# A change to a kernel

A Trainium2 kernel in raw Bass. Each change is traced through the code before it is run; then its result is given, and at the end why.

## The inputs

From the reference program:

~~~python
kernel_name = 'mk_decoder_postln_d1_seqx_r8_4ee709'
~~~

The reference program's inputs, by name, type and shape:

~~~text
x: float32 [2, 256, 128]
ctx_1024: float32 [2, 512, 128]
L0_attn_router_w: float32 [1, 128]
L0_attn_router_b: float32 [1]
L0_attn_wq: float32 [256, 128]
L0_attn_wk: float32 [256, 128]
L0_attn_wv: float32 [256, 128]
L0_xattn_Wq: float32 [16, 128, 8]
L0_xattn_bq: float32 [16, 8]
L0_xattn_Wk: float32 [16, 128, 8]
L0_xattn_bk: float32 [16, 8]
L0_xattn_Wv: float32 [16, 128, 8]
L0_xattn_bv: float32 [16, 8]
L0_xattn_Wo: float32 [128, 128]
L0_xattn_bo: float32 [128]
L0_ffn_Wg_s: float32 [256, 128]
L0_ffn_Wu_s: float32 [256, 128]
L0_ffn_Wd_s: float32 [128, 256]
L0_ffn_Wg: float32 [8, 256, 128]
L0_ffn_Wu: float32 [8, 256, 128]
L0_ffn_Wd: float32 [8, 128, 256]
L0_ffn_Wr: float32 [8, 128]
L0_ffn_rb: float32 [8]
~~~

## The kernel

This version passes the check below. Parts that the changes do not touch are left out, as marked.

~~~python
import numpy as np
import concourse.bass as bass
from concourse import mybir
from contextlib import ExitStack
F32 = mybir.dt.float32
F32R = mybir.dt.float32r
ALU = mybir.AluOpType
ACT = mybir.ActivationFunctionType
AX = mybir.AxisListType
P = 128
B, T, S, D = 2, 256, 512, 128
H, DH = 16, 8
INNER, EXPERTS = 256, 8
FFNS = EXPERTS + 1
TT, SC, IC = T // P, S // P, INNER // P
KEEP = T // 2
EPS = 1e-5
SCALE = 1.0 / float(np.sqrt(DH))
TINY = 1.2e-38
SETS = 4
I_OF = (0, 2, 1, 3)
BAND = 32
MAX_HI, MAX_LO = 24, 25
STEPS_ATT = B * H
UNITS = B * H
E_LAG = 7
PV_LAG = 8
E_BANKS = 3
FIRST_EXPERT = UNITS + PV_LAG
EARLY_UP = (FIRST_EXPERT - 4, FIRST_EXPERT - 2)
STEPS = FIRST_EXPERT + B * FFNS
def max_step(g):
    return 6 if g == 0 else 4 * g + 5
SIDE = {0: (("k0", 1),), 1: (("k0", 2), ("q0", 1)), 2: (("k1", 0), ("q0", 2)), 3: (("k0", 3), ("q0", 3)), 4: (("k1", 1),),
        5: (("x1T", 1), ("k1", 2)), 6: (("q1", 0), ("k1", 3)), 8: (("q1s", 0),), 9: (("q1s", 1),)}
CHAIN = ("oT", "hT", "attn", "x2T", "router")
CHAIN_AT = ((28, 30, 32, 34, 35), tuple(FIRST_EXPERT + f for f in (1, 2, 3, 5, 6)))
def e_ring():
    slots = []
    for n in range(FIRST_EXPERT):
        if 0 <= n - E_LAG < UNITS:
            slots += [("half", n - E_LAG, 0), ("half", n - E_LAG, 1)]
        slots += SIDE.get(n, ())
        slots += [("max", g) for g in range(B * SETS) if max_step(g) == n]
        slots += [(kind, 0) for kind, at in zip(CHAIN, CHAIN_AT[0]) if at == n]
    return slots
SLOTS = e_ring()
SLOT_OF = {item: i for i, item in enumerate(SLOTS)}
BY_ACT = ("half", "max", "k0", "q0", "k1", "x1T", "q1s")
def taken_by_act(item):
    return sum(before[0] in BY_ACT for before in SLOTS[:SLOT_OF[item] + 1])
def decoder_layer(nc, x_rows, x_flip, row_router, ctx_t, wq_bq, wk_bk, wv, wo_wr, bv_bo_br, w_gate, w_up, w_down, out):
    ctx = ExitStack()
    with ctx:
        def sb(name, shape, dt=F32):
            return ctx.enter_context(nc.sbuf_tensor(name, shape, dt))
        def sem(name):
            return ctx.enter_context(nc.semaphore(name))
        x_sb = sb("x_sb", [P, B * TT, D])
# ... lines 60 to 74 left out
        wg_hi, wg_lo, wu_hi, wu_lo = (sb(n, [P, FFNS, INNER], F32R) for n in ("wg_hi", "wg_lo", "wu_hi", "wu_lo"))
# ... lines 76 to 79 left out
        all_one = sb("all_one", [P, T])
# ... lines 81 to 93 left out
        stats_2 = sb("stats_2", [P, 2 * TT, 6])
        moments_2 = sb("moments_2", [P, 2, TT, 2])
# ... lines 96 to 109 left out
        v_aug = sb("v_aug", [P, B, SC, H, 32])
# ... lines 111 to 119 left out
        x2t_hi, x2t_lo = sb("x2t_hi", [P, B, T], F32R), sb("x2t_lo", [P, B, T], F32R)
# ... lines 121 to 132 left out
        hidden = ctx_sb[:, :].rearrange("p (f c t) -> p f c t", f=2, c=IC)
        out_sb = x1
        ring = [ctx.enter_context(nc.psum_tensor(f"ring{i}", [P, 2, 512], F32)) for i in range(2)]
        e_bank = [ctx.enter_context(nc.psum_tensor(f"e_bank{i}", [P, 512], F32)) for i in range(E_BANKS)]
        o_bank = ctx.enter_context(nc.psum_tensor("o_bank", [P, 512], F32))
        k_bank = (ring[1][:, 0, :], ring[1][:, 1, :])
        v_bank = (ring[0][:, 0, :], ring[0][:, 1, :])
        rank_bank = (e_bank[0], o_bank)
        x1T_bank, q_first, q_bank = e_bank[2], e_bank[0][:, 0:T], e_bank[1][:, 0:T]
        g_bank, u_bank = (ring[0][:, 0, :], ring[1][:, 0, :]), (ring[0][:, 1, :], ring[1][:, 1, :])
        down_bank = (e_bank[0], e_bank[1])
        ld = {n: sem("ld_" + n) for n in ("row", "x0", "x1", "flip0", "flip1", "ctx0", "ctx1", "wk", "wv", "wq", "wo",
                                          "bias", "bv", "wg", "wu", "wd")}
        ident_ready, later_ready, sel_ready, one_rows_ready, ident_r_ready, wide_blank, ones_ready = (
            sem(n) for n in ("ident_ready", "later_ready", "sel_ready", "one_rows_ready", "ident_r_ready", "wide_blank",
                             "ones_ready"))
        earlier8_ready = sem("earlier8_ready")
        v_zero = sem("v_zero")
        rw_dots, rw_ready, rw_rows, ready_to_warm, rank_done = (
            sem(n) for n in ("rw_dots", "rw_ready", "rw_rows", "ready_to_warm", "rank_done"))
        rstd_2_ready, band_zero, q_first_ready = sem("rstd_2_ready"), sem("band_zero"), sem("q_first_ready")
        v_full, v_ready = sem("v_full"), sem("v_ready")
        k_full, k_hi_ready, k_lo_ready, k_sel_full, k_band_ready = (
            sem(n) for n in ("k_full", "k_hi_ready", "k_lo_ready", "k_sel_full", "k_band_ready"))
# ... lines 157 to 168 left out
        x2_ready, x2t_ready, x2t_hi_ready, x2t_split, logits_ready, e_neg_ready = (
            sem(n) for n in ("x2_ready", "x2t_ready", "x2t_hi_ready", "x2t_split", "logits_ready", "e_neg_ready"))
        w_lo = sem("w_lo")
        g_full, u_full, y_full = sem("g_full"), sem("u_full"), sem("y_full")
        tanh_done, silu_done, hidden_ready, y_free = (sem(n) for n in ("tanh_done", "silu_done", "hidden_ready", "y_free"))
# ... lines 174 to 184 left out
        block = ctx.enter_context(nc.Block())
        @block.sync
        def _(sp):
            def load(name, dst, src):
                sp.dma_start(dst, src).then_inc(ld[name], 16)
            load("row", row_sb[:, :], row_router.to_broadcast([P, D + 1]))
            load("x0", x_sb[:, 0:TT, :], x_rows[:, 0:TT, :])
            load("flip0", flip_sb[:, 0:TT, :], x_flip[:, 0:TT, :])
            load("wq", wqb_sb[:, :], wq_bq)
            load("x1", x_sb[:, TT:, :], x_rows[:, TT:, :])
            load("flip1", flip_sb[:, TT:, :], x_flip[:, TT:, :])
            load("wg", wg_sb[:, :, :], w_gate)
            load("wu", wu_sb[:, :, :], w_up)
            load("wd", wd_sb[:, :, :, :], w_down)
            out_v = out.rearrange("b (t p) d -> p (b t) d", p=P)
            for b in range(B):
                sp.wait_ge(out_ready, b + 1)
                sp.dma_start(out_v[:, TT * b:TT * b + TT, :], out_sb[:, TT * b:TT * b + TT, :]).then_inc(stored, 16)
            sp.wait_ge(stored, 16 * B)
        @block.gpsimd
        def _(pool):
            steps = [0]
            def link(ins):
                steps[0] += 1
                ins.then_inc(pool_step, 1)
                pool.wait_ge(pool_step, steps[0])
# ... lines 211 to 222 left out
            twice = ident_hk.unsqueeze(2).to_broadcast([P, H, 2, DH])
            nc.gpsimd.tensor_copy(sel_k_hi[:, :, 0:4:2, :], twice).then_inc(sel_ready, 1)
            nc.gpsimd.tensor_copy(sel_lo[:, 2 * DH:].rearrange("p (h r) -> p h r", h=H)[:, :, 0:DH], ident_hk).then_inc(sel_ready, 1)
            nc.gpsimd.tensor_copy(sel_q_hi[:, :, 0:2, :], twice).then_inc(sel_ready, 1)
            def power(k, lo, n=TT):
                pool.wait_ge(var_ready, k + 1)
                return nc.gpsimd.tensor_tensor(rstd[:, lo:lo + n], var_eps[:, lo:lo + n], neg_half[:, 0:n], ALU.pow)
# ... lines 230 to 249 left out
            def split_weights(i):
# ... lines 251 to 254 left out
                link(nc.gpsimd.tensor_copy(hi[:, e, :], w[:, e, :]))
                nc.gpsimd.tensor_tensor(lo[:, e, :], w[:, e, :], hi[:, e, :].bitcast(F32), ALU.subtract).then_inc(w_lo, 1)
            def max_parts(g):
                hi, lo = max_wide[:, g % 2, :, :, MAX_HI], max_wide[:, g % 2, :, :, MAX_LO]
# ... lines 259 to 263 left out
                link(nc.gpsimd.tensor_copy(hi, neg_max[:, g, :, :]))
                nc.gpsimd.tensor_tensor(lo, neg_max[:, g, :, :], hi.bitcast(F32), ALU.subtract).then_inc(parts_ready, 1)
            done = 0
            for g in range(B * SETS):
# ... lines 268 to 287 left out
                x2_b = x2[:, TT * b:TT * b + TT, :].rearrange("p t d -> p (t d)")
                nc.gpsimd.tensor_tensor(x2_b, x2_b, scaled[:, m % 2, :], ALU.add).then_inc(added, 1)
        @block.scalar
        def _(act):
            def load(name, dst, src):
                act.dma_start(dst, src).then_inc(ld[name], 16)
            load("wk", wkb_sb[:, :], wk_bk)
            load("ctx0", ctx_sb[:, 0:S], ctx_t[:, 0:S])
            load("ctx1", ctx_sb[:, S:2 * S], ctx_t[:, S:2 * S])
            load("wv", wv_sb[:, :], wv)
            load("bias", bias_sb[:, :], bv_bo_br[:, D:].to_broadcast([P, D + EXPERTS]))
            load("bv", bv_sb[:, :], bv_bo_br[:, 0:D].rearrange("o (p u) -> (o p) u", u=1))
            load("wo", wor_sb[:, :], wo_wr)
            act.wait_ge(ready_to_warm, 1)
            nc.scalar.activation(warm[:, :], warm[:, :], ACT.Exp)
            def v_ones(b):
                act.wait_ge(v_zero, b + 1)
                for a in range(2):
                    nc.scalar.copy(v_aug[:, b, :, 8 * a:8 * a + 8, 16 + DH * a:16 + DH * (a + 1)],
                                   all_one[:, 0:H // 2 * DH].rearrange("p (h k) -> p h k", k=DH).unsqueeze(1).to_broadcast(
                                       [P, SC, H // 2, DH]))
            def first_band_weights():
                act.wait_ge(ld["wq"], 16)
                act.wait_ge(band_zero, 2)
                act.wait_ge(ident_ready, 1)
                nc.scalar.copy(wq_band[:, :, 0:3, :], wq_sb.rearrange("p (k h) -> p h k", h=H)[:, 0:4, :].unsqueeze(2).to_broadcast(
                    [P, 4, 3, DH])).then_inc(q_first_ready, 1)
                nc.scalar.activation(bq_band[:, :, 0:3, :], ident[:, :].rearrange("p (k h) -> p h k", h=H)[:, 0:4, :].unsqueeze(
                    2).to_broadcast([P, 4, 3, DH]), ACT.Copy, scale=bq_sb).then_inc(q_first_ready, 1)
            def k_hi_of(b):
                act.wait_ge(k_full, b + 1)
                nc.scalar.activation(k_hi[:, b, :], k_bank[b], ACT.Identity, bias=bk_sb).then_inc(k_hi_ready, 1)
            def filled(item):
                act.wait_ge(slot_full, SLOT_OF[item] + 1)
                return slot_bank(item)
            def band_of(b, s, src):
                return nc.scalar.activation(k_band[:, b, s, :], src, ACT.Identity, bias=one_rows[:, :])
            def k_band_of(s):
                act.wait_ge(k_sel_full, s + 1)
                band_of(0, s, o_bank[:, :]).then_inc(k_band_ready, 1)
            def v_of(b):
                act.wait_ge(v_full, b + 1)
                v = v_bank[b].rearrange("p (c a h k) -> p c a h k", c=SC, a=2, k=DH)
                nc.scalar.copy(v_aug[:, b, :, 0:8, 0:DH], v[:, :, 0, :, :])
                nc.scalar.copy(v_aug[:, b, :, 8:16, DH:2 * DH], v[:, :, 1, :, :]).then_inc(v_ready, 1)
            def q_first_hi():
                act.wait_ge(q_full, 1)
                nc.scalar.copy(q_band[:, 0, 0, :], q_first).then_inc(q_first_ready, 1)
            def spread_weights():
                act.wait_ge(rw_dots, 1)
                for t in range(TT, 2 * TT):
                    last = nc.scalar.activation(rw_wide[:, t, :], all_one[:, 0:P], ACT.Copy, scale=rw[:, t:t + 1])
                last.then_inc(rw_ready, 1)
            def copy_x1t(b):
                if b == 0:
                    act.wait_ge(x1T_full, 1)
                    nc.scalar.copy(x1t[:, 0, :], x1T_bank[:, 0:T]).then_inc(x1t_ready, 1)
                else:
                    nc.scalar.copy(x1t[:, 1, :], filled(("x1T", 1))[:, 0:T]).then_inc(slot_act, 1)
            def q_hi_of(b):
                if b == 0:
                    act.wait_ge(q_full, 2)
                    src = q_bank
                else:
                    src = filled(("q1", 0))
                nc.scalar.activation(q_hi[:, b, :], src[:, 0:T], ACT.Identity, bias=bq_sb).then_inc(q_hi_ready, 1)
            def normalize_x1():
                act.wait_ge(shift_ready, 1)
                for t in range(TT):
                    last = nc.scalar.activation(x1[:, TT + t, :], pre_ln[:, TT + t, :], ACT.Identity, bias=shift[:, t:t + 1],
                                                scale=rstd[:, TT + t:TT + t + 1])
                last.then_inc(x1_ready, 1)
            def empty(item):
                kind, i = item
                src = filled(item)
                if kind in ("k0", "k1"):
                    band_of(int(kind == "k1"), i, src[:, :]).then_inc(slot_act, 1)
                elif kind == "q0":
                    nc.scalar.copy(q_band[:, 0, i, :], src[:, 0:T]).then_inc(slot_act, 1)
                elif kind == "q1s":
                    nc.scalar.copy(q_band[:, 1, 2 * i:2 * i + 2, :].rearrange("p s t -> p (s t)"), src[:, :]).then_inc(slot_act, 1)
            def q_max_of(g):
                src = filled(("max", g))
                if g >= 2:
                    act.wait_ge(slot_full, SLOT_OF[("half", 4 * g - 5, 1)] + 1)
                nc.scalar.copy(q_max[:, g % 2, :], src[:, 0:T]).then_inc(slot_act, 1)
            def exps(u):
                w, jp = u // 2, u % 2
                if w >= 3 and jp == 0:
                    act.wait_ge(pv_done, w - 2)
                for half in range(2):
                    src = filled(("half", u, half))
                    nc.scalar.activation(probs[:, w % 3, 2 * jp + half, :, :], src[:, :].rearrange("p (c t) -> p c t", c=2),
                                         ACT.Exp, scale=SCALE).then_inc(slot_act, 1)
            def copy_o(pair):
                act.wait_ge(pv_done, 4 * (pair + 1))
                if pair >= 2:
                    act.wait_ge(slot_full, SLOT_OF[("oT", 0)] + 1)
                nc.scalar.copy(o_sb[:, pair % 2, :], o_bank[:, 0:T]).then_inc(o_moved, 1)
            def copy_ht():
                act.wait_ge(chain_full, 2)
                nc.scalar.activation(ht[:, :], e_bank[2][:, 0:T], ACT.Identity, bias=bv_sb[:, :]).then_inc(ht_ready, 1)
            def copy_x2t():
                act.wait_ge(chain_full, 4)
                nc.scalar.copy(x2t[:, 1, :], e_bank[2][:, 0:T]).then_inc(x2t_ready, 1)
                nc.scalar.copy(x2t_hi[:, 1, :], e_bank[2][:, 0:T]).then_inc(x2t_hi_ready, 1)
            def exp_logits(b):
                act.wait_ge(logits_ready, b + 1)
                nc.scalar.activation(e_neg[:, :, :], logits[:, :, :], ACT.Exp, scale=-1.0).then_inc(e_neg_ready, 1)
            def tanh_of(f):
                act.wait_ge(g_full, f + 1)
                if f >= 2:
                    act.wait_ge(silu_done, f - 1)
                nc.scalar.activation(tanh_sb[:, f % 2, :], g_bank[f % 2], ACT.Tanh, scale=0.5).then_inc(tanh_done, 1)
            def scale_rows(f):
                b, e = divmod(f, FFNS)
                if e == FFNS - 1:
                    return
                act.wait_ge(y_full, f + 1)
                m, y = f - b, down_bank[f % 2]
                if m >= 2:
                    act.wait_ge(added, m - 1)
                if e == 0:
                    nc.scalar.activation(scaled[:, m % 2, :], y[:, 0:TT * D], ACT.Copy, scale=0.5).then_inc(scaled_ready, 1)
                else:
                    if e == 1:
                        act.wait_ge(weights_ready, b + 1)
                    for t in range(TT):
                        last = nc.scalar.activation(scaled[:, m % 2, D * t:D * t + D], y[:, D * t:D * t + D],
                                                    ACT.Copy, scale=weight[:, b, t, e - 1:e])
                    last.then_inc(scaled_ready, 1)
            first_band_weights()
            v_ones(0)
            v_ones(1)
            k_hi_of(0)
            k_hi_of(1)
            v_of(0)
            copy_x1t(0)
            v_of(1)
            q_first_hi()
            act.wait_ge(one_rows_ready, 1)
            k_band_of(0)
            q_hi_of(0)
            for n in range(FIRST_EXPERT):
                if n in (17, 25, 33):
                    copy_o((n - 17) // 8)
                if 0 <= n - E_LAG < UNITS:
                    exps(n - E_LAG)
                for item in SIDE.get(n, ()):
                    if item[0] == "x1T":
                        copy_x1t(1)
                    elif item[0] == "q1":
                        q_hi_of(1)
                    else:
                        empty(item)
                if n == 0:
                    spread_weights()
                if n == 4:
                    normalize_x1()
                for g in range(B * SETS):
                    if n == max_step(g):
                        q_max_of(g)
            exp_logits(0)
            tanh_of(0)
            copy_o(3)
            tanh_of(1)
            for f in range(B * FFNS):
                n = FIRST_EXPERT + f
                if f and f + 1 < B * FFNS:
                    tanh_of(f + 1)
# ... lines 458 to 466 left out
        def _(dve):
            steps = [0]
            def link(ins):
                steps[0] += 1
                ins.then_inc(dve_step, 1)
                dve.wait_ge(dve_step, steps[0])
            def statistics_of(src, lo):
                for t in range(lo, lo + TT):
                    last = nc.vector.bn_stats(stats[:, t, :], src[:, t, :])
                link(last)
            def variance_of(lo, neg=False):
                for t in range(lo, lo + TT):
                    last = nc.vector.bn_aggr(moments[:, t, :], stats[:, t, :])
                link(last)
                if neg:
                    nc.vector.tensor_scalar(neg_mean[:, :], moments[:, lo:lo + TT, 0], -1.0, None, ALU.mult)
                nc.vector.tensor_scalar(var_eps[:, lo:lo + TT], moments[:, lo:lo + TT, 1], EPS, None,
                                        ALU.add).then_inc(var_ready, 1)
            def normalize(dst, src, lo, k, signal):
                dve.wait_ge(rstd_ready, k + 1)
                for t in range(lo, lo + TT):
                    last = nc.vector.tensor_scalar(dst[:, t, :], src[:, t, :], moments[:, t, 0:1], rstd[:, t:t + 1],
                                                   ALU.subtract, ALU.mult)
                last.then_inc(signal, 1)
            nc.vector.memset(warm[:, :], 0.0).then_inc(ready_to_warm, 1)
            nc.vector.memset(all_one[:, :], 1.0).then_inc(ones_ready, 1)
            for b in range(B):
                nc.vector.memset(v_aug[:, b, :, :, :], 0.0).then_inc(v_zero, 1)
            for tile in (wq_band, bq_band):
                nc.vector.memset(tile[:, :, :, :], 0.0).then_inc(band_zero, 1)
            dve.wait_ge(ident_ready, 1)
            band_rows = ident[:, :].rearrange("p (j r) -> p j r", r=BAND)
            nc.vector.tensor_reduce(one_rows[:, :], band_rows[:, :, MAX_HI:], AX.XY, ALU.add).then_inc(one_rows_ready, 1)
            link(nc.vector.tensor_reduce(neg_lo[:, :], band_rows[:, :, 2 * DH:3 * DH], AX.XY, ALU.add, negate=True))
            def row_dots(b):
                dve.wait_ge(ld[f"x{b}"], 16)
                lo = TT * b
                if b == 0:
                    dve.wait_ge(ld["row"], 16)
                for t in range(lo, lo + TT):
                    last = nc.vector.tensor_tensor_reduce(junk[:, t - lo, 0:D], x_sb[:, t, :], rw_w, 1.0, rw_b, ALU.mult,
                                                          ALU.add, rw[:, t:t + 1])
                return last
            def rank_rows(b):
                lo = TT * b
                if b == 0:
                    dve.wait_ge(later_ready, 1)
                dve.wait_ge(rw_rows, b + 1)
                for t in range(TT):
                    last = nc.vector.scalar_tensor_tensor(out=junk[:, t, :], in0=rank_bank[b][:, 0:T],
                                                          scalar=rw[:, lo + t:lo + t + 1], in1=later[:, t, :], op0=ALU.subtract,
                                                          op1=ALU.is_gt, accum_out=rank[:, lo + t:lo + t + 1])
                last.then_inc(rank_done, 1)
            def kept_rows(b):
                lo = TT * b
                dve.wait_ge(rank_done, b + 1)
                link(nc.vector.tensor_scalar(kept[:, lo:lo + TT], rank[:, lo:lo + TT], KEEP - 0.5, None, ALU.is_lt))
            def residual_1(b):
                dve.wait_ge(ld[f"flip{b}"], 16)
                for t in range(TT * b, TT * b + TT):
                    last = nc.vector.scalar_tensor_tensor(out=pre_ln[:, t, :], in0=flip_sb[:, t, :], scalar=kept[:, t:t + 1],
                                                          in1=x_sb[:, t, :], op0=ALU.mult, op1=ALU.add)
                link(last)
# ... lines 530 to 534 left out
            def q_lo_of(b):
                dve.wait_ge(q_hi_ready, b + 1)
                src = q_bank if b == 0 else slot_bank(("q1", 0))
                nc.vector.scalar_tensor_tensor(out=q_lo[:, b, :], in0=src[:, 0:T], scalar=bq_sb,
                                               in1=q_hi[:, b, :].bitcast(F32), op0=ALU.add,
                                               op1=ALU.subtract).then_inc(q_lo_ready, 1)
            def q_first_band():
                dve.wait_ge(q_first_ready, 3)
                nc.vector.scalar_tensor_tensor(out=q_band[:, 0, 0, :], in0=q_band[:, 0, 0, :].bitcast(F32), scalar=neg_lo[:, :],
                                               in1=q_first, op0=ALU.mult, op1=ALU.add).then_inc(q_band_ready, 1)
            dve.wait_ge(ld["x0"], 16)
            for t in range(TT):
                last = nc.vector.bn_stats(stats_2[:, t, :], x_sb[:, t, :])
            link(row_dots(0))
            for t in range(TT):
                last = nc.vector.tensor_scalar(rw_wide[:, t, :], all_one[:, 0:P], rw[:, t:t + 1], None, ALU.mult)
            last.then_inc(rw_ready, 1)
            dve.wait_ge(ld["flip0"], 16)
            link(nc.vector.tensor_tensor(x_sum[:, :, :], x_sb[:, 0:TT, :], flip_sb[:, 0:TT, :], ALU.add))
            for t in range(TT):
                last = nc.vector.bn_stats(stats_2[:, TT + t, :], x_sum[:, t, :])
            link(last)
            for i in range(2):
                for t in range(TT):
                    last = nc.vector.bn_aggr(moments_2[:, i, t, :], stats_2[:, TT * i + t, :])
            link(last)
            nc.vector.tensor_scalar(var_eps_2[:, :, :], moments_2[:, :, :, 1], EPS, None, ALU.add).then_inc(var_ready, 1)
            rank_rows(0)
            dve.wait_ge(rstd_2_ready, 1)
            nc.vector.tensor_copy(moments_2[:, :, :, 1], var_eps_2[:, :, :])
            kept_rows(0)
# ... lines 566 to 578 left out
            def chain_src(kind, b):
                if b == 0:
                    dve.wait_ge(slot_full, SLOT_OF[(kind, 0)] + 1)
                else:
                    dve.wait_ge(chain_full, CHAIN.index(kind) + 1)
                return chain_bank(kind, b)
            def divide(b):
                src = chain_src("oT", b)[:, :].rearrange("p (t q x) -> p t q x", t=TT, x=32)
                link(nc.vector.reciprocal(inv_den[:, :, :, :], src[:, :, :, 16:32:8].rearrange("p t q a -> p t a q")))
                if b == 1:
                    dve.wait_ge(slot_full, SLOT_OF[("hT", 0)] + 1)
                for t in range(TT):
                    own = src[:, t, :, 0:16].rearrange("p q (a k) -> p a q k", a=2)
                    inv = inv_den[:, t, :, :].unsqueeze(3).to_broadcast([P, 2, 8, DH])
                    last = nc.vector.tensor_tensor(h_rows[:, t, :].rearrange("p (a q k) -> p a q k", a=2, k=DH), own, inv, ALU.mult)
                last.then_inc(h_ready, 1)
                dve.wait_ge(h_ready, b + 1)
# ... lines 596 to 647 left out
            def hidden_of(f):
# ... lines 649 to 652 left out
                nc.vector.tensor_tensor(hidden[:, f % 2, :, :].rearrange("p c t -> p (c t)"), u_bank[f % 2], silu2[:, f % 2, :],
                                        ALU.mult).then_inc(hidden_ready, 1)
            def add_rows(b, t, e, src, dst):
                return nc.vector.scalar_tensor_tensor(out=dst[:, TT * b + t, :], in0=src,
# ... lines 657 to 685 left out
            for n in range(STEPS_ATT):
                g, t, jp = n // 4, n // 2 % 2, n % 2
                dve.wait_ge(scores_full, n + 1)
                nc.vector.tensor_reduce(neg_max[:, g, t, 2 * jp:2 * jp + 2], ring[n % 2][:, :, :], AX.X,
                                        ALU.max, negate=True).then_inc(maxima, 1)
                if n == 0:
                    q_lo_of(0)
                if n == 1:
                    rank_rows(1)
                if n == 2:
                    kept_rows(1)
                    residual_1(1)
                    statistics_of(pre_ln, TT)
                    variance_of(TT, neg=True)
                if n == 6:
                    q_lo_of(1)
                if n == CHAIN_AT[0][0]:
                    divide(0)
                if n == CHAIN_AT[0][1]:
                    dve.wait_ge(ld["bv"], 16)
                    copy_ht()
# ... lines 707 to 740 left out
        def _(pe):
            def keep_busy(dst, count):
                for _ in range(count):
                    nc.tensor.matmul(dst[:, 0:P], all_one[:, 0:P], all_one[:, 0:P], start=True, stop=True)
            def k_proj(b):
                pe.wait_ge(ld[f"ctx{b}"], 16)
                if b == 0:
                    pe.wait_ge(ld["wk"], 16)
                nc.tensor.matmul(k_bank[b], wk_sb, ctx_sb[:, S * b:S * b + S], start=True, stop=True).then_inc(k_full, 1)
            def high(sel, s):
                return sel[:, 4 * I_OF[s]:4 * I_OF[s] + 4, :, :].rearrange("p h n k -> p (h n k)")
            def low(s, eights):
                first = 2 * DH + P * I_OF[s] - DH * eights
                return sel_lo[:, first:first + P]
            def k_select_into(dst, b, s):
                pe.wait_ge(k_lo_ready, b + 1)
                nc.tensor.matmul(dst, high(sel_k_hi, s), k_hi[:, b, :], start=True, stop=False)
                return nc.tensor.matmul(dst, low(s, 1), k_lo[:, b, :], start=False, stop=True)
            def q_select_into(dst, b, s):
                pe.wait_ge(q_lo_ready, b + 1)
                nc.tensor.matmul(dst, high(sel_q_hi, s), q_hi[:, b, :], start=True, stop=False)
                return nc.tensor.matmul(dst, low(s, 2), q_lo[:, b, :], start=False, stop=True)
            def v_proj(b):
                if b == 0:
                    pe.wait_ge(ld["wv"], 16)
                for c in range(SC):
                    last = nc.tensor.matmul(v_bank[b][:, P * c:P * c + P], ctx_sb[:, S * b + P * c:S * b + P * c + P],
                                            wv_sb[:, :], start=True, stop=True)
                last.then_inc(v_full, 1)
            def spread_rows(b):
                if b == 0:
                    pe.wait_ge(ident_ready, 1)
                pe.wait_ge(rw_ready, b + 1)
                for t in range(TT):
                    last = nc.tensor.transpose(rank_bank[b][:, P * t:P * t + P], rw_wide[:, TT * b + t, :], ident[:, :])
                last.then_inc(rw_rows, 1)
            def x1_transposed_into(dst, b):
                pe.wait_ge(x1_ready, b + 1)
                for t in range(TT):
                    last = nc.tensor.transpose(dst[:, P * t:P * t + P], x1[:, TT * b + t, :], ident[:, :])
                return last
            def q_proj_into(dst, b):
                if b == 0:
                    pe.wait_ge(ld["wq"], 16)
                    pe.wait_ge(x1t_ready, 1)
                else:
                    pe.wait_ge(slot_act, taken_by_act(("x1T", 1)))
                return nc.tensor.matmul(dst[:, 0:T], wq_sb, x1t[:, b, :], start=True, stop=True)
            pe.wait_ge(ones_ready, 1)
            keep_busy(e_bank[2], 16)
            spread_rows(0)
            k_proj(0)
            k_proj(1)
            v_proj(0)
            v_proj(1)
            pe.wait_ge(q_first_ready, 2)
            pe.wait_ge(rank_done, 1)
            nc.tensor.matmul(q_first, bq_band[:, :, :, :].rearrange("p h n k -> p (h n k)"), all_one[:, :], start=True, stop=False)
            x1_transposed_into(x1T_bank, 0).then_inc(x1T_full, 1)
            keep_busy(e_bank[1], 1)
            pe.wait_ge(x1t_ready, 1)
            nc.tensor.matmul(q_first, wq_band[:, :, :, :].rearrange("p h n k -> p (h n k)"), x1t[:, 0, :], start=False,
                             stop=True).then_inc(q_full, 1)
            pe.wait_ge(sel_ready, 3)
            k_select_into(o_bank[:, :], 0, 0).then_inc(k_sel_full, 1)
            q_proj_into(q_bank, 0).then_inc(q_full, 1)
            def scores(n):
                dst = ring[n % 2]
                if n >= 2:
                    pe.wait_ge(maxima, n - 1)
                if n == 0:
                    pe.wait_ge(v_ready, 2)
                if n == 1:
                    pe.wait_ge(k_lo_ready, 2)
                g, t, jp = n // 4, n // 2 % 2, n % 2
                b, s = divmod(g, SETS)
                if n % 4 == 0:
                    if g == 0:
                        pe.wait_ge(k_band_ready, 1)
                        pe.wait_ge(q_band_ready, 1)
                    elif b == 0:
                        pe.wait_ge(slot_act, max(taken_by_act(("k0", s)), taken_by_act(("q0", s))))
                    else:
                        pe.wait_ge(slot_act, max(taken_by_act(("k1", s)), taken_by_act(("q1s", s // 2))))
                for jj in range(2):
                    band = slice(BAND * (2 * jp + jj), BAND * (2 * jp + jj) + BAND)
                    last = nc.tensor.matmul(dst[:, jj, :], q_band[band, b, s, P * t:P * t + P], k_band[band, b, s, :],
                                            start=True, stop=True, tile_position=(band.start, 0))
                last.then_inc(scores_full, 1)
            def take_slot(item):
# ... lines 831 to 845 left out
                return slot_bank(item)
            def scores_t(u):
                g, cp, jp = u // 4, u // 2 % 2, u % 2
                b, s = divmod(g, SETS)
                if u % 4 == 0:
                    pe.wait_ge(slot_act, taken_by_act(("max", g)))
                for half in range(2):
                    dst = take_slot(("half", u, half))
                    j = 2 * jp + half
                    band = slice(BAND * j, BAND * j + BAND)
                    for cc in range(2):
                        c = 2 * cp + cc
                        last = nc.tensor.matmul(dst[:, T * cc:T * cc + T], k_band[band, b, s, P * c:P * c + P],
                                                q_max[band, g % 2, :], start=True, stop=True, tile_position=(band.start, 0))
                    last.then_inc(slot_full, 1)
            def max_rows(g):
                dst = take_slot(("max", g))
                b, s = divmod(g, SETS)
                if g == 0:
                    pe.wait_ge(ident_r_ready, 1)
                nc.tensor.matmul(dst[:, 0:T], ident_r[:, :], q_band[:, b, s, :], start=True, stop=False)
                pe.wait_ge(parts_ready, g + 1)
                for t in range(TT):
                    last = nc.tensor.matmul(dst[:, P * t:P * t + P], max_wide[:, g % 2, t, :, :].rearrange("p j r -> p (j r)"),
                                            ident_r[:, :], start=False, stop=(t == TT - 1))
                last.then_inc(slot_full, 1)
# ... lines 872 to 889 left out
            def outputs_transposed(b):
                dst, full = chain_dst("oT", b)
                pe.wait_ge(o_moved, 2 * b + 2)
                for t in range(TT):
                    for pair in range(2):
                        last = nc.tensor.transpose(dst[:, T * t + P * pair:T * t + P * pair + P],
                                                   o_sb[:, pair, P * t:P * t + P], ident[:, :])
                last.then_inc(full, 1)
            def rows_transposed(b):
                dst, full = chain_dst("hT", b)
                pe.wait_ge(h_ready, b + 1)
                for t in range(TT):
                    last = nc.tensor.transpose(dst[:, P * t:P * t + P], h_rows[:, t, :], ident[:, :])
                last.then_inc(full, 1)
            def attn_out(b):
                dst, full = chain_dst("attn", b)
# ... lines 906 to 908 left out
                for t in range(TT):
                    last = nc.tensor.matmul(dst[:, D * t:D * t + D], ht[:, P * t:P * t + P], wo_sb, start=True, stop=True)
                last.then_inc(full, 1)
            def x2_transposed(b):
                dst, full = chain_dst("x2T", b)
# ... lines 914 to 916 left out
                for t in range(TT):
                    last = nc.tensor.transpose(dst[:, P * t:P * t + P], x2[:, TT * b + t, :], ident[:, :])
                last.then_inc(full, 1)
            def router(b):
                dst, full = chain_dst("router", b)
                pe.wait_ge(x2t_ready, b + 1)
                if b == 1:
                    pe.wait_ge(x2t_hi_ready, 2)
                for t in range(TT):
                    last = nc.tensor.matmul(dst[:, EXPERTS * t:EXPERTS * (t + 1)], x2t[:, b, P * t:P * t + P], wr_sb,
                                            start=True, stop=True)
                last.then_inc(full, 1)
            def up(f):
                b, e = divmod(f, FFNS)
                if f == 0:
                    pe.wait_ge(w_lo, 2 * FFNS)
                    pe.wait_ge(maxima, STEPS_ATT)
                pe.wait_ge(x2t_hi_ready, b + 1)
                for hi, lo, dst, full, used in ((wg_hi, wg_lo, g_bank, g_full, silu_done),
                                                (wu_hi, wu_lo, u_bank, u_full, hidden_ready)):
                    if f >= 2:
                        pe.wait_ge(used, f - 1)
                    for c in range(IC):
                        for k, (w, x) in enumerate(((hi, x2t_hi), (lo, x2t_hi), (hi, x2t_lo))):
                            if k == 2:
                                pe.wait_ge(x2t_split, b + 1)
                            last = nc.tensor.matmul(dst[f % 2][:, T * c:T * c + T], w[:, e, P * c:P * c + P], x[:, b, :],
                                                    start=(k == 0), stop=(k == 2))
                    last.then_inc(full, 1)
            def down(f):
                e = f % FFNS
                pe.wait_ge(hidden_ready, f + 1)
                if f == 0:
                    pe.wait_ge(ld["wd"], 16)
                    pe.wait_ge(slot_act, taken_by_act(SLOTS[-1]))
                elif f >= 2:
                    if (f - 2) % FFNS == FFNS - 1:
                        pe.wait_ge(y_free, (f - 2) // FFNS + 1)
                    else:
                        pe.wait_ge(scaled_ready, f - 2 - (f - 2) // FFNS + 1)
                for t in range(TT):
                    for c in range(IC):
                        last = nc.tensor.matmul(rows_of(f, t), hidden[:, f % 2, c, P * t:P * t + P],
                                                wd_sb[:, e, c, :], start=(c == 0), stop=(c == IC - 1))
                    if f == B * FFNS - 1 and t == 0:
                        last.then_inc(first_rows_full, 1)
                last.then_inc(y_full, 1)
# ... lines 964 to 976 left out
                    last = q_proj_into(dst, 1)
                last.then_inc(slot_full, 1)
            chain = (outputs_transposed, rows_transposed, attn_out, x2_transposed, router)
            for n in range(STEPS):
                if n < STEPS_ATT:
                    scores(n)
                if 0 <= n - E_LAG < UNITS:
                    scores_t(n - E_LAG)
                if n == 1:
                    pe.wait_ge(k_band_ready, 1)
                    spread_rows(1)
                for item in SIDE.get(n, ()):
                    side(item)
                for g in range(B * SETS):
                    if n == max_step(g):
                        max_rows(g)
                v = n - PV_LAG
                if 0 <= v < UNITS and v % 2:
                    p_v(v // 2, 0)
                if 2 <= v <= UNITS and v % 2 == 0:
                    p_v(v // 2 - 1, 1)
                if n < FIRST_EXPERT:
                    for kind, at in zip(chain, CHAIN_AT[0]):
                        if n == at:
                            kind(0)
                if n in EARLY_UP:
                    up(EARLY_UP.index(n))
                if n >= FIRST_EXPERT:
                    f = n - FIRST_EXPERT
                    if f + 2 < B * FFNS:
                        up(f + 2)
                    down(f)
                    for kind, at in zip(chain, CHAIN_AT[1]):
                        if n == at:
                            kind(1)
def kernel(x, ctx_1024, L0_attn_router_w, L0_attn_router_b, L0_attn_wq, L0_attn_wk, L0_attn_wv, L0_xattn_Wq, L0_xattn_bq,
           L0_xattn_Wk, L0_xattn_bk, L0_xattn_Wv, L0_xattn_bv, L0_xattn_Wo, L0_xattn_bo, L0_ffn_Wg_s, L0_ffn_Wu_s,
# ... lines 1014 to 1017 left out
    def rows(v):
        return a(v).reshape(B * TT, P, D).transpose(1, 0, 2)
    def by_width(w):
        return a(w).transpose(1, 2, 0).reshape(D, DH * H)
    up = [np.concatenate([a(s)[None], a(w)]) for s, w in
          ((L0_ffn_Wg_s, L0_ffn_Wg), (L0_ffn_Wu_s, L0_ffn_Wu), (L0_ffn_Wd_s, L0_ffn_Wd))]
# ... lines 1024 to 1039 left out
    args = [nc.dram_tensor(n, v.shape, mybir.dt.from_np(v.dtype), kind="ExternalInput").ap() for n, v in arrays.items()]
    args.append(nc.dram_tensor("out_dram", (B, T, D), F32, kind="ExternalOutput").ap())
# ... lines 1042 to 1045 left out
~~~

## The check

Each version is built for the chip and then run in the instruction-level simulator with its race detector on. The run must end, and the outputs must be finite and agree with the reference within bounds. A version can fail by a data race, a semaphore race, a deadlock, NaN or inf, wrong values, a read of memory that it has not written, or a refusal by the build. The simulator fills memory that was never written with NaN and refuses most reads of bytes that still belong to an earlier tile.

## Change 1, to the kernel above

~~~diff
--- before.py
+++ after.py
@@ -23,23 +23,26 @@
 MAX_HI, MAX_LO = 24, 25
 STEPS_ATT = B * H
 UNITS = B * H
-E_LAG = 7
 PV_LAG = 8
 E_BANKS = 3
 FIRST_EXPERT = UNITS + PV_LAG
-EARLY_UP = (FIRST_EXPERT - 4, FIRST_EXPERT - 2)
+EARLY_UP = {36: ("gate", 0), 37: ("up", 0), 38: ("gate", 1), 39: ("up", 1)}
 STEPS = FIRST_EXPERT + B * FFNS
 def max_step(g):
-    return 6 if g == 0 else 4 * g + 5
-SIDE = {0: (("k0", 1),), 1: (("k0", 2), ("q0", 1)), 2: (("k1", 0), ("q0", 2)), 3: (("k0", 3), ("q0", 3)), 4: (("k1", 1),),
-        5: (("x1T", 1), ("k1", 2)), 6: (("q1", 0), ("k1", 3)), 8: (("q1s", 0),), 9: (("q1s", 1),)}
+    return 4 * g + 5
+def unit_of(n):
+    u = n - 6 if n < 9 else n - 7
+    return u if 0 <= u < UNITS and n != 9 else None
+SIDE = {0: (("k0", 1),), 1: (("k0", 2), ("q0", 1)), 2: (("k0", 3), ("q0", 2)), 3: (("k1", 0), ("q0", 3)),
+        4: (("k1", 1), ("k1", 2)), 5: (("k1", 3),), 10: (("x1T", 1),), 11: (("q1", 0),), 13: (("q1s", 0),), 14: (("q1s", 1),)}
+FILLED = (6, 7, 8)
 CHAIN = ("oT", "hT", "attn", "x2T", "router")
 CHAIN_AT = ((28, 30, 32, 34, 35), tuple(FIRST_EXPERT + f for f in (1, 2, 3, 5, 6)))
 def e_ring():
     slots = []
     for n in range(FIRST_EXPERT):
-        if 0 <= n - E_LAG < UNITS:
-            slots += [("half", n - E_LAG, 0), ("half", n - E_LAG, 1)]
+        if unit_of(n) is not None:
+            slots += [("half", unit_of(n), 0), ("half", unit_of(n), 1)]
         slots += SIDE.get(n, ())
         slots += [("max", g) for g in range(B * SETS) if max_step(g) == n]
         slots += [(kind, 0) for kind, at in zip(CHAIN, CHAIN_AT[0]) if at == n]
@@ -136,7 +139,7 @@
         e_bank = [ctx.enter_context(nc.psum_tensor(f"e_bank{i}", [P, 512], F32)) for i in range(E_BANKS)]
         o_bank = ctx.enter_context(nc.psum_tensor("o_bank", [P, 512], F32))
         k_bank = (ring[1][:, 0, :], ring[1][:, 1, :])
-        v_bank = (ring[0][:, 0, :], ring[0][:, 1, :])
+        v_bank, k_sel_bank = (ring[0][:, 0, :], o_bank[:, :]), ring[0][:, 1, :]
         rank_bank = (e_bank[0], o_bank)
         x1T_bank, q_first, q_bank = e_bank[2], e_bank[0][:, 0:T], e_bank[1][:, 0:T]
         g_bank, u_bank = (ring[0][:, 0, :], ring[1][:, 0, :]), (ring[0][:, 1, :], ring[1][:, 1, :])
@@ -188,7 +191,6 @@
             def load(name, dst, src):
                 sp.dma_start(dst, src).then_inc(ld[name], 16)
             load("row", row_sb[:, :], row_router.to_broadcast([P, D + 1]))
-            load("x0", x_sb[:, 0:TT, :], x_rows[:, 0:TT, :])
             load("flip0", flip_sb[:, 0:TT, :], x_flip[:, 0:TT, :])
             load("wq", wqb_sb[:, :], wq_bq)
             load("x1", x_sb[:, TT:, :], x_rows[:, TT:, :])
@@ -291,6 +293,7 @@
         def _(act):
             def load(name, dst, src):
                 act.dma_start(dst, src).then_inc(ld[name], 16)
+            load("x0", x_sb[:, 0:TT, :], x_rows[:, 0:TT, :])
             load("wk", wkb_sb[:, :], wk_bk)
             load("ctx0", ctx_sb[:, 0:S], ctx_t[:, 0:S])
             load("ctx1", ctx_sb[:, S:2 * S], ctx_t[:, S:2 * S])
@@ -301,7 +304,6 @@
             act.wait_ge(ready_to_warm, 1)
             nc.scalar.activation(warm[:, :], warm[:, :], ACT.Exp)
             def v_ones(b):
-                act.wait_ge(v_zero, b + 1)
                 for a in range(2):
                     nc.scalar.copy(v_aug[:, b, :, 8 * a:8 * a + 8, 16 + DH * a:16 + DH * (a + 1)],
                                    all_one[:, 0:H // 2 * DH].rearrange("p (h k) -> p h k", k=DH).unsqueeze(1).to_broadcast(
@@ -324,9 +326,10 @@
                 return nc.scalar.activation(k_band[:, b, s, :], src, ACT.Identity, bias=one_rows[:, :])
             def k_band_of(s):
                 act.wait_ge(k_sel_full, s + 1)
-                band_of(0, s, o_bank[:, :]).then_inc(k_band_ready, 1)
+                band_of(0, s, k_sel_bank).then_inc(k_band_ready, 1)
             def v_of(b):
                 act.wait_ge(v_full, b + 1)
+                act.wait_ge(v_zero, b + 1)
                 v = v_bank[b].rearrange("p (c a h k) -> p c a h k", c=SC, a=2, k=DH)
                 nc.scalar.copy(v_aug[:, b, :, 0:8, 0:DH], v[:, :, 0, :, :])
                 nc.scalar.copy(v_aug[:, b, :, 8:16, DH:2 * DH], v[:, :, 1, :, :]).then_inc(v_ready, 1)
@@ -416,23 +419,26 @@
                         last = nc.scalar.activation(scaled[:, m % 2, D * t:D * t + D], y[:, D * t:D * t + D],
                                                     ACT.Copy, scale=weight[:, b, t, e - 1:e])
                     last.then_inc(scaled_ready, 1)
-            first_band_weights()
+            act.wait_ge(ones_ready, 1)
             v_ones(0)
             v_ones(1)
+            first_band_weights()
             k_hi_of(0)
             k_hi_of(1)
             v_of(0)
             copy_x1t(0)
-            v_of(1)
-            q_first_hi()
             act.wait_ge(one_rows_ready, 1)
             k_band_of(0)
+            q_first_hi()
+            v_of(1)
             q_hi_of(0)
             for n in range(FIRST_EXPERT):
                 if n in (17, 25, 33):
                     copy_o((n - 17) // 8)
-                if 0 <= n - E_LAG < UNITS:
-                    exps(n - E_LAG)
+                if unit_of(n) is not None:
+                    exps(unit_of(n))
+                if n == 0:
+                    spread_weights()
                 for item in SIDE.get(n, ()):
                     if item[0] == "x1T":
                         copy_x1t(1)
@@ -440,15 +446,14 @@
                         q_hi_of(1)
                     else:
                         empty(item)
-                if n == 0:
-                    spread_weights()
-                if n == 4:
+                if n == 9:
                     normalize_x1()
+                if n == 37:
+                    exp_logits(0)
+                    tanh_of(0)
                 for g in range(B * SETS):
                     if n == max_step(g):
                         q_max_of(g)
-            exp_logits(0)
-            tanh_of(0)
             copy_o(3)
             tanh_of(1)
             for f in range(B * FFNS):
@@ -491,7 +496,11 @@
             nc.vector.memset(warm[:, :], 0.0).then_inc(ready_to_warm, 1)
             nc.vector.memset(all_one[:, :], 1.0).then_inc(ones_ready, 1)
             for b in range(B):
-                nc.vector.memset(v_aug[:, b, :, :, :], 0.0).then_inc(v_zero, 1)
+                for a in range(2):
+                    for r in range(2):
+                        first = 16 * r + DH * (1 - a)
+                        last = nc.vector.memset(v_aug[:, b, :, 8 * a:8 * a + 8, first:first + DH], 0.0)
+                last.then_inc(v_zero, 1)
             for tile in (wq_band, bq_band):
                 nc.vector.memset(tile[:, :, :, :], 0.0).then_inc(band_zero, 1)
             dve.wait_ge(ident_ready, 1)
@@ -545,6 +554,9 @@
             dve.wait_ge(ld["x0"], 16)
             for t in range(TT):
                 last = nc.vector.bn_stats(stats_2[:, t, :], x_sb[:, t, :])
+            link(last)
+            for t in range(TT):
+                nc.vector.bn_aggr(moments_2[:, 0, t, :], stats_2[:, t, :])
             link(row_dots(0))
             for t in range(TT):
                 last = nc.vector.tensor_scalar(rw_wide[:, t, :], all_one[:, 0:P], rw[:, t:t + 1], None, ALU.mult)
@@ -554,9 +566,8 @@
             for t in range(TT):
                 last = nc.vector.bn_stats(stats_2[:, TT + t, :], x_sum[:, t, :])
             link(last)
-            for i in range(2):
-                for t in range(TT):
-                    last = nc.vector.bn_aggr(moments_2[:, i, t, :], stats_2[:, TT * i + t, :])
+            for t in range(TT):
+                last = nc.vector.bn_aggr(moments_2[:, 1, t, :], stats_2[:, TT + t, :])
             link(last)
             nc.vector.tensor_scalar(var_eps_2[:, :, :], moments_2[:, :, :, 1], EPS, None, ALU.add).then_inc(var_ready, 1)
             rank_rows(0)
@@ -690,14 +701,15 @@
                                         ALU.max, negate=True).then_inc(maxima, 1)
                 if n == 0:
                     q_lo_of(0)
-                if n == 1:
+                if n == 3:
                     rank_rows(1)
-                if n == 2:
+                if n == 4:
                     kept_rows(1)
                     residual_1(1)
+                if n == 5:
                     statistics_of(pre_ln, TT)
                     variance_of(TT, neg=True)
-                if n == 6:
+                if n == 11:
                     q_lo_of(1)
                 if n == CHAIN_AT[0][0]:
                     divide(0)
@@ -760,13 +772,14 @@
                 pe.wait_ge(q_lo_ready, b + 1)
                 nc.tensor.matmul(dst, high(sel_q_hi, s), q_hi[:, b, :], start=True, stop=False)
                 return nc.tensor.matmul(dst, low(s, 2), q_lo[:, b, :], start=False, stop=True)
-            def v_proj(b):
+            def v_proj(b, chunks):
                 if b == 0:
                     pe.wait_ge(ld["wv"], 16)
-                for c in range(SC):
+                for c in chunks:
                     last = nc.tensor.matmul(v_bank[b][:, P * c:P * c + P], ctx_sb[:, S * b + P * c:S * b + P * c + P],
                                             wv_sb[:, :], start=True, stop=True)
-                last.then_inc(v_full, 1)
+                if chunks[-1] == SC - 1:
+                    last.then_inc(v_full, 1)
             def spread_rows(b):
                 if b == 0:
                     pe.wait_ge(ident_ready, 1)
@@ -791,25 +804,25 @@
             spread_rows(0)
             k_proj(0)
             k_proj(1)
-            v_proj(0)
-            v_proj(1)
+            v_proj(0, range(SC))
             pe.wait_ge(q_first_ready, 2)
             pe.wait_ge(rank_done, 1)
             nc.tensor.matmul(q_first, bq_band[:, :, :, :].rearrange("p h n k -> p (h n k)"), all_one[:, :], start=True, stop=False)
             x1_transposed_into(x1T_bank, 0).then_inc(x1T_full, 1)
-            keep_busy(e_bank[1], 1)
+            v_proj(1, range(1))
+            pe.wait_ge(sel_ready, 3)
+            k_select_into(k_sel_bank, 0, 0).then_inc(k_sel_full, 1)
             pe.wait_ge(x1t_ready, 1)
             nc.tensor.matmul(q_first, wq_band[:, :, :, :].rearrange("p h n k -> p (h n k)"), x1t[:, 0, :], start=False,
                              stop=True).then_inc(q_full, 1)
-            pe.wait_ge(sel_ready, 3)
-            k_select_into(o_bank[:, :], 0, 0).then_inc(k_sel_full, 1)
             q_proj_into(q_bank, 0).then_inc(q_full, 1)
+            v_proj(1, range(1, SC))
             def scores(n):
                 dst = ring[n % 2]
                 if n >= 2:
                     pe.wait_ge(maxima, n - 1)
                 if n == 0:
-                    pe.wait_ge(v_ready, 2)
+                    pe.wait_ge(v_ready, 1)
                 if n == 1:
                     pe.wait_ge(k_lo_ready, 2)
                 g, t, jp = n // 4, n // 2 % 2, n % 2
@@ -926,23 +939,23 @@
                     last = nc.tensor.matmul(dst[:, EXPERTS * t:EXPERTS * (t + 1)], x2t[:, b, P * t:P * t + P], wr_sb,
                                             start=True, stop=True)
                 last.then_inc(full, 1)
-            def up(f):
+            def up(part, f):
                 b, e = divmod(f, FFNS)
-                if f == 0:
+                if f == 0 and part == "gate":
                     pe.wait_ge(w_lo, 2 * FFNS)
                     pe.wait_ge(maxima, STEPS_ATT)
                 pe.wait_ge(x2t_hi_ready, b + 1)
-                for hi, lo, dst, full, used in ((wg_hi, wg_lo, g_bank, g_full, silu_done),
-                                                (wu_hi, wu_lo, u_bank, u_full, hidden_ready)):
-                    if f >= 2:
-                        pe.wait_ge(used, f - 1)
-                    for c in range(IC):
-                        for k, (w, x) in enumerate(((hi, x2t_hi), (lo, x2t_hi), (hi, x2t_lo))):
-                            if k == 2:
-                                pe.wait_ge(x2t_split, b + 1)
-                            last = nc.tensor.matmul(dst[f % 2][:, T * c:T * c + T], w[:, e, P * c:P * c + P], x[:, b, :],
-                                                    start=(k == 0), stop=(k == 2))
-                    last.then_inc(full, 1)
+                hi, lo, dst, full, used = {"gate": (wg_hi, wg_lo, g_bank, g_full, silu_done),
+                                           "up": (wu_hi, wu_lo, u_bank, u_full, hidden_ready)}[part]
+                if f >= 2:
+                    pe.wait_ge(used, f - 1)
+                for c in range(IC):
+                    for k, (w, x) in enumerate(((hi, x2t_hi), (lo, x2t_hi), (hi, x2t_lo))):
+                        if k == 2:
+                            pe.wait_ge(x2t_split, b + 1)
+                        last = nc.tensor.matmul(dst[f % 2][:, T * c:T * c + T], w[:, e, P * c:P * c + P], x[:, b, :],
+                                                start=(k == 0), stop=(k == 2))
+                last.then_inc(full, 1)
             def down(f):
                 e = f % FFNS
                 pe.wait_ge(hidden_ready, f + 1)
@@ -980,16 +993,22 @@
             for n in range(STEPS):
                 if n < STEPS_ATT:
                     scores(n)
-                if 0 <= n - E_LAG < UNITS:
-                    scores_t(n - E_LAG)
-                if n == 1:
-                    pe.wait_ge(k_band_ready, 1)
-                    spread_rows(1)
+                if unit_of(n) is not None:
+                    scores_t(unit_of(n))
                 for item in SIDE.get(n, ()):
                     side(item)
+                if n == 2:
+                    pe.wait_ge(v_ready, 2)
+                    spread_rows(1)
                 for g in range(B * SETS):
                     if n == max_step(g):
                         max_rows(g)
+                if n in FILLED:
+                    if n == FILLED[0]:
+                        pe.wait_ge(rank_done, 2)
+                    keep_busy(o_bank, 2)
+                if n == FIRST_EXPERT - 1:
+                    up(*EARLY_UP[n])
                 v = n - PV_LAG
                 if 0 <= v < UNITS and v % 2:
                     p_v(v // 2, 0)
@@ -999,12 +1018,13 @@
                     for kind, at in zip(chain, CHAIN_AT[0]):
                         if n == at:
                             kind(0)
-                if n in EARLY_UP:
-                    up(EARLY_UP.index(n))
+                if n in EARLY_UP and n < FIRST_EXPERT - 1:
+                    up(*EARLY_UP[n])
                 if n >= FIRST_EXPERT:
                     f = n - FIRST_EXPERT
                     if f + 2 < B * FFNS:
-                        up(f + 2)
+                        up("gate", f + 2)
+                        up("up", f + 2)
                     down(f)
                     for kind, at in zip(chain, CHAIN_AT[1]):
                         if n == at:
~~~

### Trace

1. The diff, hunk by hunk.
- Constants: `E_LAG` goes; `EARLY_UP` becomes per-part; `max_step(0)` is 5; `FILLED` is new; `unit_of` and a new `SIDE` reshape the e_bank slot ring.
- PSUM: `v_bank[1]` is `o_bank`; `k_sel_bank` is `ring[0][:, 1, :]`.
- Loads: "x0" moves from the SP queue to the ACT queue.
- ACT: `v_ones` drops its `v_zero` wait and `v_of` gains it; a `ones_ready` wait is added; `k_band_of`, `q_first_hi`, `v_of(1)`, `spread_weights`, `normalize_x1`, `exp_logits(0)`, `tanh_of(0)` move.
- DVE: `v_aug` is zeroed in pieces; `bn_aggr` is split; `rank_rows(1)`, the statistics and `q_lo_of(1)` move later.
- PE: `v_proj` takes chunks; `k_select_into` moves ahead of the second `q_first` matmul; `scores(0)` waits `v_ready` 1; `spread_rows(1)` moves to n=2; `keep_busy(o_bank, 2)` at 6, 7, 8; `up` is split.

2. Does piecewise zeroing leave `v_aug` holes? For a=0, `first` is 8 and 24, so bytes of elements 8:16 and 24:32 are zeroed; ACT writes 0:8 and 16:24. For a=1 zeros go to 0:8 and 16:24, ACT writes 8:16 and 24:32. All 32 elements are covered, and the memsets are disjoint from `v_ones`, so removal of that wait costs nothing. `v_ones` reads `all_one`, now covered by `act.wait_ge(ones_ready, 1)`. The zeros reach PE through `v_zero`, then `v_of`, then `v_ready`. Closed.

3. Are the new PSUM homes free? `v_proj(1, range(1))` is the first use of `o_bank`; chunk 0 raises nothing since `chunks[-1]` is 0, and chunks 1..3 raise `v_full` to 2. Each chunk is start+stop, so cleared written-bits harm no open sum. `spread_rows(1)` rewrites `o_bank` after `pe.wait_ge(v_ready, 2)`. `k_sel_bank` is a different bank from `v_bank[0]`. `scores(0)` overwrites both: `v_ready` 1 covers `v_of(0)`, `k_band_ready` 1 in the `g == 0` branch covers `k_band_of(0)`. `scores(1)` takes ring[1] after `k_lo_ready` 2, as `k_lo` follows `k_hi`. Closed.

4. Is the open `q_first` sum in e_bank[0] damaged? Between its two matmuls PE writes e_bank[2], `o_bank` and ring[0] bank 1 only. Closed.

5. Can the new prologue deadlock? PE waits `k_lo_ready` 1 before the matmul that raises `q_full` to 1. ACT does `copy_x1t(0)`, `k_band_of(0)`, `q_first_hi`, `v_of(1)`, which follows PE's order: x1T, k_sel, q_first, q1 projection, v chunks. DVE's `q_first_band` waits `q_first_ready` 3, hence on `q_full`. If DVE called `k_lo_of(0)` only after `q_first_band`, this would be a cycle. Those calls lie in left-out lines; no printed line shows that order. This remains the main uncertainty.

6. Slot order. `unit_of`: 6→0, 7→1, 8→2, 9→none, 10→3, 38→31. `SLOTS`: slots 0..2 remain k0.1, k0.2, q0.1, so the first takers of the e_banks keep their slots. Then k0.3, q0.2, k1.0, q0.3, k1.1, k1.2, k1.3, max0, half(0). PE issues halves, sides, max per step, as `e_ring` does; ACT drains exps, sides, then `q_max_of`. Fourteen side items in both versions, so late slots keep their banks. `take_slot` is left out.

7. Do consumers find their data? scores(4) needs k0.1 and q0.1 (n 0, 1); scores(8) k0.2, q0.2; scores(16) k1.0 (n=3) and q1s.0 (n=13). Unit 0 at n=6 follows max0 at n=5; unit 4 at n=11 follows max1 at n=9. The q_max guard at g=2, n=13, waits half(3,1), taken at n=10. `p_v(1,0)` at n=11 needs unit 3, taken at n=10. Closed as far as printed.

8. The x1 path for batch 1. DVE reaches n=5 after `scores(5)`, which PE issues before `max_rows(0)` in the same step. So even if the pool raises to a power before `max_parts(0)`, `var_ready` arrives without needing max0. ACT normalizes at n=9; PE takes x1T at n=10, `copy_x1t(1)` follows, and q1 at n=11. DVE's `q_lo_of(1)` at n=11 waits `q_hi_ready` 2, which ACT gives after the n=11 slot. The bank is retaken by half(6,0) at n=13, while scores(13) already needs maxima 12. No cycle.

9. `rank_rows(1)` at DVE n=3 needs `rw_rows` 2 from PE n=2. That needs ACT's `spread_weights` at n=0, which waits `rw_dots`; its producer call is left out, and no printed loop step contains `row_dots(1)`. PE's scores(3) is waited by DVE first, and scores(3) waits maxima 2, already given. No cycle.

10. `keep_busy(o_bank, 2)`: at n=6 `rank_done` 2 is waited, so DVE has finished reading `rank_bank[1]`. At n=8 v=0 calls no `p_v`; the first is at n=9, v=1. The dummy products therefore precede every output sum in that bank. PE's own matmuls complete in program order, per the Trainium skill's TensorE page. Closed.

11. Early experts. Gate 0 at 36 waits `maxima` 32, then up 0 at 37, gate 1 at 38, up 1 at 39 through the separate branch: each once. Later steps issue both parts for f+2. ACT at n=37 waits `logits_ready` 1 and `g_full` 1. PE reaches gate 0 needing only exps through unit 28 for slots half(29,*), drained at ACT n=35; the router was issued at 35. ACT's exps(30) comes before the wait, so half(30) is drained too. No cycle in the printed part.

12. The `bn_aggr` split: `link(last)` orders the first stats; the unlinked group-0 aggregates finish before the later `link(last)`, since the VectorE queue is strict FIFO and that linked op comes after them; the Trainium skill's warning on same-engine reads is met by that semaphore wait before `var_eps_2`. "x0" on the ACT queue keeps its own semaphore, waited to 16 by DVE.

13. Weighing. No printed line gives a fault. The riskiest new access is `o_bank` holding v, closed by `pe.wait_ge(v_ready, 2)`, then by `rank_done` 2. The residual risk is a hang from the DVE order of step 5. The forecast is a pass.

Verdict before the run: it passes the check (chance of passing: 82 in 100).

### Result

The version passed the check.

## Why change 1 passed

A near version failed with a data race:

~~~text
RaceCondition: Single-core race (core 0)
READ(all_one) without proper synchronization with prior op WRITE(all_one) which is DVE instruction #2, but this READ is only synchronized with DVE instructions through #1.
Prior Instruction I-620 : DVE Memset out=[dt.float32@all_one_set:[[256, 128], [1, 256]]] mode=Const constant=1065353216  update:S[ones_ready]++1
Current Instruction I-261 : ACT TensorCopy out=[dt.float32@v_aug_set+16:[[4096, 128], [512, 4], [32, 8], [1, 8]]] in=[dt.float32@all_one_set:[[256, 128], [0, 4], [1, 64]]] 
~~~

From that version to this one:

~~~diff
--- before.py
+++ after.py
@@ -420,4 +420,5 @@
                                                     ACT.Copy, scale=weight[:, b, t, e - 1:e])
                     last.then_inc(scaled_ready, 1)
+            act.wait_ge(ones_ready, 1)
             v_ones(0)
             v_ones(1)
~~~

The change could most easily have broken at `v_ones`. It reads `all_one`, which DVE fills. The removed line `act.wait_ge(v_zero, b + 1)` was meant for `v_aug`, but it also ordered that read: DVE issues the `all_one` memset before the `v_aug` memsets that raise `v_zero`. Before the change, `first_band_weights()` also ran ahead of `v_ones`, and its `act.wait_ge(band_zero, 2)` reaches a still later DVE memset; the change moves that call behind `v_ones`, so both covers are gone.

The new `first` slices make the `v_aug` zeros disjoint from the ones: for a=0 the zeros are 8:16 and 24:32 and the ones 16:24; for a=1 the zeros are 0:8 and 16:24 and the ones 24:32. The wait on the zeros can therefore move to `v_of`. The `all_one` dependency remains, and `act.wait_ge(ones_ready, 1)` carries it.

The near version differs only in lacking that line. Its message names the pair: I-620, the DVE memset raising `ones_ready`, and I-261, the ACT copy from `all_one` into `v_aug`. ACT was synchronized only through DVE #1, which the code shows is the `warm` memset covered by `ready_to_warm`; `all_one` is #2. Issue order on DVE tells ACT nothing without a wait that reaches #2. That rule comes from the message; the Trainium skill's overview likewise states that engines synchronize only through semaphores. The near version was not run on a chip; an early read there could put wrong ones into `v_aug`.

The trace in hindsight. Step 2 decided it: it names the `ones_ready` line as cover for the `all_one` read. Its words "so removal of that wait costs nothing" are false: the removal, together with the move of `first_band_weights()` behind `v_ones`, cost the `all_one` ordering, as the near run shows. Step 1's list of moved ACT calls leaves out `first_band_weights()`, whose `band_zero` wait had been a second cover. Step 5's "q1 projection" is false: `q_proj_into(q_bank, 0)` projects batch 0, and ACT's `v_of(1)` precedes `q_hi_of(0)`, the reverse of PE's last two. Step 8's "scores(13) already needs maxima 12" is true but does not order `q_lo_of(1)`, which follows the twelfth reduction; protection there rests on the unprinted `take_slot`. Steps 5, 6, 9 and 11 also rest partly on left-out lines. The pass settles step 5's deadlock doubt in the simulator. Step 13 ranks `o_bank` riskiest; the near version fell at `all_one`.

To carry over. When a change drops or moves a cross-engine wait because its named buffer no longer needs it there, list every earlier write by the signalling engine that the wait also covered, and check that each operand still read, such as a constant source, is still covered by a wait that reaches its write.
